# A change to a kernel

A Trainium2 kernel in raw Bass. Each change is traced through the code before it is run; then its result is given, and at the end why.

## The inputs

From the reference program:

~~~python
kernel_name = 'mk_adaln_attn_ffn_d1_seqx_r4_608ff7'
~~~

The reference program's inputs, by name, type and shape:

~~~text
x: float32 [64, 64, 512]
itok_B_0_7: int32 [64]
itok_B_0_6: int32 [64]
L0_cond_weights: float32 [8, 64, 64]
L0_attn_Wq: float32 [512, 2048]
L0_attn_Wk: float32 [512, 2048]
L0_attn_Wv: float32 [512, 2048]
L0_attn_Wb: float32 [512, 16]
L0_attn_bb: float32 [16]
L0_attn_Wg: float32 [512, 2048]
L0_attn_Wo: float32 [2048, 512]
L0_attn_qconv_w: float32 [2048, 4]
L0_attn_qconv_b: float32 [2048]
L0_attn_kconv_w: float32 [2048, 4]
L0_attn_kconv_b: float32 [2048]
L0_attn_qn_w: float32 [128]
L0_attn_qn_b: float32 [128]
L0_attn_kn_w: float32 [128]
L0_attn_kn_b: float32 [128]
L0_cond2_W: float32 [512, 512]
L0_cond2_A: float32 [8, 16, 512]
L0_cond2_Bm: float32 [8, 512, 16]
L0_cond2_scalings: float32 [8]
L0_ffn_weight: float32 [512, 512]
L0_ffn_bias: float32 [512]
~~~

## The kernel

This version passes the check below. Parts that the changes do not touch are left out, as marked.

~~~python
from contextlib import ExitStack
import concourse.bass as bass
from concourse import mybir
F32 = mybir.dt.float32
F32R = mybir.dt.float32r
BF16 = mybir.dt.bfloat16
I32 = mybir.dt.int32
ALU = mybir.AluOpType
ACT = mybir.ActivationFunctionType
AX = mybir.AxisListType
P = 128
LN_EPS = 1e-5
# ... lines 13 to 45 left out
def adaln_attn_ffn(nc, x, subjects, adapters, cond_w, Wq, Wk, Wv, Wb, bb, Wg, Wo, qconv_w, qconv_b,
                   kconv_w, kconv_b, qn_w, qn_b, kn_w, kn_b, W2, A2, B2, scalings, ffn_w, ffn_b, out):
    B, L, D = x.shape
    H = Wb.shape[1]
# ... lines 50 to 52 left out
    GROUP = 512
    GROUPS = TOK // GROUP
    HT = GROUP // P
    ROWS = GROUP // L
    SET = 4
    SETS = H // SET
    UNITS = GROUPS * H
    HALF = GROUP // 2
# ... lines 61 to 64 left out
    SLOTS = UNITS + 11
# ... lines 66 to 71 left out
    keep_rows = nc.dram_tensor("keep_rows", [H, TOK], F32).ap()
    parts = {n: nc.dram_tensor(f"parts_{n}", [H, P, 2, 512], F32).ap() for n in "qkgvo"}
    parts_w2 = nc.dram_tensor("parts_w2", [KC, P, 2, 512], F32).ap()
    gamma_row = nc.dram_tensor("gamma_row", [D], F32).ap()
    with ExitStack() as ctx:
        def sb(name, shape, dt=F32):
            return ctx.enter_context(nc.sbuf_tensor(name, shape, dt))
        def bank(name):
            return ctx.enter_context(nc.psum_tensor(name, [P, 512], F32))
        def sem(name):
            return ctx.enter_context(nc.semaphore(name))
        w_both = {n: sb(f"w{n}", [P, 2, KC, P], F32R) for n in "qkg"}
        w_big = {n: sb(f"w{n}", [P, 2, KC, D], F32R) for n in "ov"}
        ht_hi, ht_lo = sb("ht_hi", [P, KC, GROUP], F32R), sb("ht_lo", [P, KC, GROUP], F32R)
        v = sb("v", [P, 2, HT, D])
        og_hi, og_lo = sb("og_hi", [P, OG_RING, GROUP], F32R), sb("og_lo", [P, OG_RING, GROUP], F32R)
        acc = sb("acc", [P, 2, HT, D])
        y = {n: sb(f"y_{n}", [P, GROUP]) for n in "qk"}
        s_hi = {n: sb(f"s_hi_{n}", [P, GROUP], F32R) for n in "qk"}
        s_lo = {n: sb(f"s_lo_{n}", [P, GROUP], F32R) for n in "qk"}
# ... lines 92 to 98 stand in the diff
        rows_b = sb("rows_b", [P, 2, D])
        gamma_b, bias_b = rows_b[:, 0, :], rows_b[:, 1, :]
        raw = rows_b
        tern = sb("tern", [P, KC, D], BF16)
        xq, xqt = sb("xq", [P, 2, D], BF16), sb("xqt", [P, 2, D], BF16)
        hb = sb("hb", [P, 2, D])
        a_hi, a_lo = sb("a_hi", [P, KC, P], F32R), sb("a_lo", [P, KC, P], F32R)
        b_hi, b_lo = sb("b_hi", [P, D], F32R), sb("b_lo", [P, D], F32R)
        xam = sb("xam", [P, HALF])
        xam_hi, xam_lo = sb("xam_hi", [P, HALF], F32R), sb("xam_lo", [P, HALF], F32R)
        x2_hi, x2_lo = sb("x2_hi", [P, KC, HALF], F32R), sb("x2_lo", [P, KC, HALF], F32R)
        wb = sb("wb", [P, 2 * KC * H + P - H], F32R)
        ident = sb("ident", [P, P])
        ident_bf = sb("ident_bf", [P, P], BF16)
# ... lines 113 to 119 stand in the diff
        ad_scale = sb("ad_scale", [P, B])
        subj_row = sb("subj_row", [1, B], I32)
# ... lines 122 to 129 stand in the diff
        var = bank("var")
# ... lines 131 to 151 stand in the diff
        def tiles_at(U, at):
            g, h = divmod(U, H)
            if h not in SLOT_TILES:
                return []
            return [(kind, (g + d) * SETS + s if s is not None else g + d, t)
                    for kind, d, s, t in SLOT_TILES[h][at] if 0 <= g + d < GROUPS]
        ring_order = [("cond", 0, t) for t in range(HT)]
        for U in range(SLOTS):
            ring_order += [t for at in range(2) for t in tiles_at(U, at) if t[0] not in NO_BANK]
            if 0 <= U - 3 < UNITS:
                ring_order.append(("pv", U - 3, 0))
        ring_no = {t: n for n, t in enumerate(ring_order)}
        def ring_bank(kind, n, t):
            return ring[ring_no[kind, n, t] % 2]
        def made(kind, n, t=0):
            no = ring_no[kind, n, t]
            return S[f"ring_mm{no % 2}"], no // 2 + 1
        def taken(kind, n, t=0):
            no = ring_no[kind, n, t]
            return S[f"ring_free{no % 2}"], no // 2 + 1
# ... lines 172 to 181 left out
        split_no = {b: n for n, b in enumerate(split_order)}
# ... lines 183 to 206 left out
        def _(sp):
# ... lines 208 to 219 left out
                sp.dma_start(acc[:, g % 2], x_rows[g].rearrange("i p d -> p i d")).then_inc(S["x_in"], 16)
            def load_cond(g):
                if g:
                    sp.wait_ge(*made("cond", g - 1, HT - 1))
                for b in range(ROWS):
                    subj = sp.value_load(subj_row[0:1, bass.ds(g * ROWS + b, 1)], min_val=0, max_val=cond_w.shape[0] - 1)
                    at = L * (b % 2)
                    sp.dma_start(cond_pair[at:at + L, b // 2, at:at + L], cond_w[subj]).then_inc(S["cond_in"], 16)
            def load_head(name, u):
                sp.wait_ge(S[f"proj_{name}"], u)
                if u == H:
                    sp.wait_ge(S[f"saved_{name}"], 16 * H)
                sp.dma_start(block_both(name, u % H), parts[name][u % H]).then_inc(S[f"w{name}_in"], 16)
            def load_keep(u):
                g, h = divmod(u, H)
                if h == 0:
                    sp.wait_ge(S["keep_out"], 16 * (g + 1))
                if u > 1:
                    sp.wait_ge(S["scanned"], u - 1)
                rows = keep_rows[h:h + 1, g * GROUP:(g + 1) * GROUP].rearrange("o (i b t) -> o b i t", b=2, t=L)
# ... lines 240 to 245 stand in the diff
                    if s == SETS:
                        sp.wait_ge(S["saved_v"], 16 * H)
                n = (s % SETS) * SET + part
                sp.dma_start(block_both("v", n), parts["v"][n]).then_inc(S["wv_in"], 16)
            def load_o(s, part):
                if part == 0:
                    if s % SETS:
                        sp.wait_ge(*made("o", s - 1, HT - 1))
                    else:
                        sp.wait_ge(*made("h", s // SETS - 1, HT - 1))
                n = (s % SETS) * SET + part
                sp.dma_start(block_both("o", n), parts["o"][n]).then_inc(S["wo_in"], 16)
            def load_w2(g, part):
                if part == 0:
                    sp.wait_ge(*made("o", SETS * g + SETS - 1, HT - 1))
                    if g == 0:
                        sp.wait_ge(S["saved_o"], 16 * H)
                        sp.wait_ge(S["w2_out"], 64)
                sp.dma_start(block_both("o", part), parts_w2[part]).then_inc(S["wo_in"], 16)
            for b in split_order[:RAW_SLOTS]:
# ... lines 266 to 278 left out
            for i, (cw, cb) in enumerate(((qconv_w, qconv_b), (kconv_w, kconv_b))):
# ... lines 280 to 285 left out
            sp.dma_start(ad_src[:, 0:B].bitcast(I32), adapters.rearrange("(o b) -> o b", o=1).broadcast_to([P, B])
                         ).then_inc(S["setup_in"], 16)
            sp.dma_start(ad_src[:, 64:65], scalings.rearrange("(n o u) -> n o u", o=1, u=1).broadcast_to([NAD, RANK, 1])
# ... lines 289 to 291 left out
            sp.wait_ge(S["setup_dve"], SETUP_GAMMA)
            sp.dma_start(gamma_row.rearrange("(t p) -> p t", p=P), st[:, 1, :]).then_inc(S["gamma_out"], 16)
            sp.wait_ge(S["setup_dve"], SETUP_W2)
            for k in range(KC):
                sp.dma_start(parts_w2[k], block_both("o", k)).then_inc(S["w2_out"], 16)
            for U in range(SLOTS):
# ... lines 298 to 313 left out
                    for b in blocks:
                        load_raw(b)
                    if U == H + 2:
                        for b in split_order[-RAW_SLOTS:]:
                            sp.wait_ge(S["w_split"], split_no[b] + 1)
                            save(*b)
                if H <= U + 1 < UNITS:
                    load_head("q", U + 1)
                    load_head("k", U + 1)
                if 0 <= U - 1 < UNITS:
                    load_keep(U - 1)
                if h == 0 and g < GROUPS:
                    sp.wait_ge(S["keep_done"], 2 * g + 2)
                    sp.dma_start(keep_rows[:, g * GROUP:(g + 1) * GROUP], hb[0:H, 0, :]).then_inc(S["keep_out"], 16)
                if h == 4 and g == 1:
                    sp.wait_ge(S["w_split"], len(split_order))
                    sp.wait_ge(S["gamma_out"], 16)
                    sp.dma_start(gamma_b, gamma_row.rearrange("(o d) -> o d", o=1).broadcast_to([P, D])).then_inc(S["rows_in"], 16)
                    sp.dma_start(bias_b, ffn_b.rearrange("(o d) -> o d", o=1).broadcast_to([P, D])).then_inc(S["rows_in"], 16)
# ... lines 333 to 338 stand in the diff
                    for t in range(2):
                        sp.wait_ge(*taken("f", g - 1, t))
                        sp.dma_start(out_rows[g - 1, t], acc[:, (g - 1) % 2, t, :]).then_inc(S["out_done"], 16)
                if h == 10 and g >= 1:
                    for t in range(2, 4):
                        sp.wait_ge(*taken("f", g - 1, t))
                        sp.dma_start(out_rows[g - 1, t], acc[:, (g - 1) % 2, t, :]).then_inc(S["out_done"], 16)
                if h == 12 and g + 1 < GROUPS:
                    load_x(g + 1)
                    load_cond(g + 1)
            sp.wait_ge(S["out_done"], 16 * HT * GROUPS)
        @block.gpsimd
        def _(pool):
            G = nc.gpsimd
            pool.memset(ident[:], 0.0).then_inc(S["setup_pool"], 1)
            pool.memset(cond_pair[:], 0.0).then_inc(S["setup_pool"], 1)
            pool.memset(wb[:].bitcast(F32), 0.0).then_inc(S["setup_pool"], 1)
            pool.memset(eps_ln[:], LN_EPS).then_inc(S["setup_pool"], 1)
            pool.wait_ge(S["setup_pool"], 1)
            pool.affine_select(out=ident[:], in_=ident[:], compare_op=ALU.not_equal, fill=1.0, base=0,
# ... lines 359 to 368 left out
            def split_lo(block_):
# ... lines 370 to 373 left out
                G.tensor_tensor(lo, raw_slot(name, no), hi.bitcast(F32), ALU.subtract).then_inc(S["w_split"], 1)
            def silu_hi(x_, u):
# ... lines 376 to 378 left out
                G.tensor_scalar(s_hi[x_][:], y[x_][:], 1.0, 0.0, ALU.mult, ALU.add).then_inc(S[f"shi_{x_}"], 1)
            def gated_lo(u):
                pool.wait_ge(S["oghi"], u + 1)
                G.tensor_tensor(og_lo[:, u % OG_RING, :], gt[:, u % GT_RING, :], og_hi[:, u % OG_RING, :].bitcast(F32),
                                ALU.subtract).then_inc(S["oglo"], 1)
            def affine(u):
                for x_ in "qk":
                    pool.wait_ge(S[f"n_{x_}"], u + 1)
                    c = c_[x_][:, u % C_RING, :]
                    G.tensor_scalar(c, c, ln[x_][:, 2:3], ln[x_][:, 1:2], ALU.mult, ALU.add).then_inc(S[f"aff_{x_}"], 1)
            def add_bias(g, t):
# ... lines 390 to 393 left out
                G.tensor_tensor(a, a, bias_b, ALU.add).then_inc(S["biased"], 1)
            for b in split_blocks(-1):
                split_lo(b)
            for U in range(SLOTS):
                g, h = divmod(U, H)
                blocks = split_blocks(U) if U < H + 3 else []
                if 0 <= U - 4 < UNITS:
                    gated_lo(U - 4)
                if U < UNITS:
                    silu_hi("q", U)
                for b in blocks:
                    if b[0] in "qvo":
                        split_lo(b)
                if U < UNITS:
                    silu_hi("k", U)
                for b in blocks:
                    if b[0] in "kg":
                        split_lo(b)
                if 0 <= U - 2 < UNITS:
                    affine(U - 2)
                if h in (5, 6) and g >= 1:
                    for t in (2 * (h - 5), 2 * (h - 5) + 1):
                        add_bias(g - 1, t)
        @block.vector
        def _(dve):
            V = nc.vector
            count = [0]
            def step(ins):
                count[0] += 1
# ... lines 423 to 429 stand in the diff
            for t in range(HT):
# ... lines 431 to 441 stand in the diff
            step(V.tensor_tensor(wb_pairs[:, :, 1, :], wb_raw, wb_pairs[:, :, 0, :].bitcast(F32), ALU.subtract))
            dve.wait_ge(S["setup_in"], 16 * SETUP_LOADS)
            for n in "qk":
                step(V.tensor_scalar(ln[n][:, 2:3], ln[n][:, 0:1], -0.5, None, ALU.mult))
            hot = st[:, 2:4, :].rearrange("p a b -> p (a b)")
            step(V.tensor_reduce(st[:, 4, 0:1], hot, AX.X, ALU.add))
            step(V.tensor_copy(ad_scale[:], ad_src[:, 0:B].bitcast(I32)))
            step(V.tensor_scalar(ad_scale[:], ad_scale[:], st[:, 4, 0:1], ad_src[:, 64:65], ALU.is_equal, ALU.mult))
            dve.wait_ge(S["setup_act"], 4)
            step(V.tensor_scalar(st[:, 1, :], st[:, 0, :], 1.0 / D, None, ALU.mult))
            assert count[0] == SETUP_GAMMA
            step(V.tensor_scalar(st[:, 5, :], st[:, 1, :], FFN_EPS, None, ALU.add))
            step(V.reciprocal(st[:, 6, :], st[:, 5, :]))
            for t in range(KC):
                f = w2_src[:, 1, t, :]
                step(V.tensor_scalar(f, f, st[:, 6, t:t + 1], ROUND, ALU.mult, ALU.add))
            for t in range(KC):
                f = w2_src[:, 1, t, :]
                step(V.tensor_scalar(f, f, ROUND, 1.0, ALU.subtract, ALU.min))
            for t in range(KC):
                step(V.tensor_scalar((xqt, xq)[t // 2][:, t % 2, :], w2_src[:, 1, t, :], -1.0, None, ALU.max))
            assert count[0] == SETUP_TERN
            for k in range(KC):
                dve.wait_ge(S["setup_pe"], k + 1)
                bank_ = (pj_a, pj_b, cen["q"], cen["k"])[k]
                step(V.tensor_copy(w_big["o"][:, 0, k, :], bank_[:]))
                step(V.tensor_tensor(w_big["o"][:, 1, k, :], bank_[:], w_big["o"][:, 0, k, :].bitcast(F32), ALU.subtract))
            assert count[0] == SETUP_W2
            dve.wait_ge(S["setup_pe"], 5)
            a_rows = [a[:].rearrange("p k c -> p (k c)") for a in (a_hi, a_lo)]
            step(V.tensor_copy(a_rows[0], var[:]))
            step(V.tensor_tensor(a_rows[1], var[:], a_rows[0].bitcast(F32), ALU.subtract))
            dve.wait_ge(S["setup_pe"], 6)
            step(V.tensor_copy(b_hi[:], m0[:]))
            step(V.tensor_tensor(b_lo[:], m0[:], b_hi[:].bitcast(F32), ALU.subtract))
            for t in range(KC):
                dve.wait_ge(S["setup_pe"], 7 + t)
                step(V.tensor_copy(tern[:, :, t * P:(t + 1) * P],
                                   (ring[0], ring[1], pj_a, pj_b)[t][:].bitcast(BF16)[:, 0:D]
                                   .rearrange("p (k c) -> p k c", k=KC)))
            assert count[0] == SETUP_DVE, count[0]
            def cond_lo(g, t):
                dve.wait_ge(S["ht_hi"], g * HT + t + 1)
                V.tensor_tensor(ht_lo[:, :, t * P:(t + 1) * P],
                                ring_bank("cond", g, t)[:].rearrange("p (k c) -> p k c", k=KC),
                                ht_hi[:, :, t * P:(t + 1) * P].bitcast(F32), ALU.subtract).then_inc(taken_sem("cond", g, t), 1)
            def keep_row(g):
# ... lines 489 to 491 left out
                row = hb[0:H, 0, :]
                V.tensor_scalar(row, hb[0:H, 1, :], -1.0, 1.0, ALU.mult, ALU.add).then_inc(S["keep_done"], 1)
                dve.wait_ge(S["keep_done"], 2 * g + 1)
                V.memset(rows8(row)[:, :, 0:1], 0.0).then_inc(S["keep_done"], 1)
# ... lines 496 to 499 left out
            def scale_v(s, t):
# ... lines 501 to 505 left out
                bt = beta_tok[:, t, h0:h0 + SET].rearrange("p (h o) -> p h o", o=1).broadcast_to([P, SET, P])
                V.tensor_tensor(v[:, s % 2, t, :].rearrange("p (h c) -> p h c", h=SET),
                                ring_bank("v", s, t)[:].rearrange("p (h c) -> p h c", h=SET), bt, ALU.mult
                                ).then_inc(taken_sem("v", s, t), 1)
            def accumulate(s, t):
                dve.wait_ge(*made("o", s, t))
                a = acc[:, s // SETS % 2, t, :]
                V.tensor_tensor(a, a, ring_bank("o", s, t)[:], ALU.add).then_inc(taken_sem("o", s, t), 1)
            def x2_low(g, t):
                dve.wait_ge(S["x2_hi"], g * HT + t + 1)
                cols = slice(t % 2 * P, t % 2 * P + P)
                V.tensor_tensor(x2_lo[:, :, cols], ring_bank("x2", g, t)[:].rearrange("p (k c) -> p k c", k=KC),
                                x2_hi[:, :, cols].bitcast(F32), ALU.subtract).then_inc(taken_sem("x2", g, t), 1)
            def adapt(g, i):
# ... lines 520 to 522 left out
                V.tensor_tensor(rows8(xam[:]), rows8(ring_bank("xa", g, i)[:, 0:HALF]), sc.broadcast_to([P, HROWS, L]),
                                ALU.mult).then_inc(taken_sem("xa", g, i), 1)
# ... lines 525 to 529 left out
                V.tensor_tensor(xam_lo[:], xam[:], xam_hi[:].bitcast(F32), ALU.subtract).then_inc(S["xam_lo"], 1)
            def row_scales(g, p):
# ... lines 532 to 537 left out
                for t in (2 * p, 2 * p + 1):
                    dve.wait_ge(*taken("h", g, t))
                    V.tensor_reduce(st[:, 1, t:t + 1], hb[:, t % 2, :], AX.X, ALU.max,
                                    apply_absolute_value=True).then_inc(S["absmax"], 1)
                dve.wait_ge(S["absmax"], HT * g + 2 * p + 2)
                small(V.tensor_scalar(st[:, 2, pair], st[:, 0, pair], 1.0 / D, FFN_EPS, ALU.mult, ALU.add))
                dve.wait_ge(S["row_seed"], PAIRS * g + p + 1)
                small(V.tensor_tensor(st[:, 4, pair], st[:, 3, pair], st[:, 3, pair], ALU.mult))
                small(V.tensor_tensor(st[:, 4, pair], st[:, 4, pair], st[:, 2, pair], ALU.mult))
                small(V.tensor_scalar(st[:, 4, pair], st[:, 4, pair], -0.5, 1.5, ALU.mult, ALU.add))
                small(V.tensor_tensor(st[:, 5, pair], st[:, 4, pair], st[:, 3, pair], ALU.mult))
                xs = st[:, 8, pair]
                small(V.tensor_tensor(st[:, 6, pair], st[:, 1, pair], st[:, 5, pair], ALU.mult))
                small(V.tensor_scalar(xs, st[:, 6, pair], 1.0 / QB, None, ALU.mult))
                small(V.tensor_scalar(st[:, 6, pair], xs, FFN_EPS, None, ALU.add))
                small(V.reciprocal(st[:, 7, pair], st[:, 6, pair]))
                small(V.tensor_tensor(st[:, 7, pair], st[:, 7, pair], st[:, 5, pair], ALU.mult))
                assert k[0] == SMALL
            def quantize(g, t):
                no = HT * g + t + 1
                a = hb[:, t % 2, :]
                V.tensor_scalar(a, a, st[:, 7, t:t + 1], QB, ALU.mult, ALU.min).then_inc(S["qa"], 1)
                dve.wait_ge(S["qa"], no)
                V.tensor_scalar(a, a, -QB, ROUND, ALU.max, ALU.add).then_inc(S["qb"], 1)
# ... lines 562 to 564 left out
                elif g:
                    dve.wait_ge(*made("xqt", g - 1, t + 2))
                V.tensor_scalar(xq[:, t % 2, :], a, ROUND, None, ALU.subtract).then_inc(S["quant"], 1)
            def scale_out(g, t):
# ... lines 569 to 572 left out
                V.scalar_tensor_tensor(out=bank_[:], in0=bank_[:], scalar=st[:, 8, t:t + 1], in1=gamma_b,
                                       op0=ALU.mult, op1=ALU.mult).then_inc(S["scaled"], 1)
# ... lines 575 to 577 left out
                V.tensor_tensor(a, a, bank_[:], ALU.add).then_inc(taken_sem("f", g, t), 1)
            def take(U, at):
                for kind, n, t in tiles_at(U, at):
                    if kind == "cond":
                        cond_lo(n, t)
                    elif kind == "z":
                        keep_row(n)
                    elif kind == "bt":
                        beta_columns(n)
                    elif kind == "v":
                        scale_v(n, t)
                    elif kind == "o":
                        accumulate(n, t)
                    elif kind == "x2":
                        x2_low(n, t)
                    elif kind == "xa":
                        adapt(n, t)
                    elif kind == "small":
                        row_scales(n, t)
                    elif kind == "quant":
                        quantize(n, t)
                    elif kind == "f":
                        scale_out(n, t)
            def scan(u):
# ... lines 602 to 604 left out
                V.tensor_tensor_scan(decay[:], keep[:, u % 2, :], ident_in[:].rearrange("p a b -> p (a b)"),
                                     0.0, ALU.mult, ALU.add).then_inc(S["scanned"], 1)
            def taps(x_, u):
                i, h = "qk".index(x_), u % H
                dve.wait_ge(S[f"tap0_{x_}"], u + 1)
                yy, pp = rows8(y[x_][:]), rows8(pj[x_][:])
                for k in range(1, 4):
                    if k > 1:
                        dve.wait_ge(S[f"tap_{x_}"], 3 * u + k - 1)
                    V.scalar_tensor_tensor(out=yy[:, :, k:], in0=pp[:, :, :L - k], scalar=conv[:, i, h, 3 - k:4 - k],
                                           in1=yy[:, :, k:], op0=ALU.mult, op1=ALU.add).then_inc(S[f"tap_{x_}"], 1)
            def silu_lo(x_, u):
                dve.wait_ge(S[f"shi_{x_}"], u + 1)
                if u:
                    dve.wait_ge(S[f"cen_{x_}"], u)
                V.tensor_tensor(s_lo[x_][:], y[x_][:], s_hi[x_][:].bitcast(F32), ALU.subtract).then_inc(S[f"slo_{x_}"], 1)
            def newton(m):
                dve.wait_ge(S["seed"], m + 1)
                V.scalar_tensor_tensor(out=var[:], in0=var[:], scalar=LN_EPS, in1=rstd[:], op0=ALU.add, op1=ALU.mult
                                       ).then_inc(S["newton_a"], 1)
                dve.wait_ge(S["newton_a"], m + 1)
                V.tensor_tensor(var[:], var[:], rstd[:], ALU.mult).then_inc(S["newton_b"], 1)
# ... lines 627 to 642 stand in the diff
                V.tensor_tensor(decay[:], m0[:, 0:HALF], decay[:], ALU.mult).then_inc(S["weighed"], 1)
            def gate_out(u):
                dve.wait_ge(*made("pv", u))
                dve.wait_ge(S["gated"], u + 1)
                t = gt[:, u % GT_RING, :]
                for b, bank_ in enumerate((ring_bank("pv", u, 0), m0)):
                    th = even_odd(t, b)
                    V.tensor_tensor(th, bank_[:, 0:HALF].rearrange("p (i t) -> p i t", t=L), th, ALU.mult
                                    ).then_inc((taken_sem("pv", u), S["og_odd"])[b], 1)
            for t in range(HT):
                cond_lo(0, t)
            for U in range(SLOTS):
                if 0 <= U - 3 < UNITS:
# ... lines 656 to 675 stand in the diff
                if 0 <= U - 3 < UNITS:
                    gate_out(U - 3)
        @block.scalar
        def _(act):
            A = nc.scalar
            act.wait_ge(S["dense_in"], 32)
            for t in range(KC):
                A.activation(junk[t], w2_src[:, 1, t, :], ACT.Abs, accum_out=st[:, 0, t:t + 1]).then_inc(S["setup_act"], 1)
            def split_hi(block_):
                name, n = block_
                no = split_no[block_]
                act.wait_ge(S[f"raw_in{no % RAW_SLOTS}"], 16 * (no // RAW_SLOTS + 1))
                if name in "qkg":
                    if n:
                        act.wait_ge(S[f"proj_{name}"], n)
                        act.wait_ge(S[f"saved_{name}"], 16 * n)
                else:
                    if n >= SET:
                        act.wait_ge(*made(name, n // SET - 1, HT - 1))
                        act.wait_ge(S[f"saved_{name}"], 16 * (n // SET * SET))
                    elif name == "o":
                        act.wait_ge(S["w2_out"], 64)
                A.activation(block_tile(name, n)[0], raw_slot(name, no), ACT.Identity).then_inc(S["w_hi_done"], 1)
            def cond_hi(g, t):
                act.wait_ge(*made("cond", g, t))
                A.activation(ht_hi[:, :, t * P:(t + 1) * P],
                             ring_bank("cond", g, t)[:].rearrange("p (k c) -> p k c", k=KC), ACT.Identity
                             ).then_inc(S["ht_hi"], 1)
            def beta_rows(g):
# ... lines 705 to 709 left out
                A.activation(hb[0:H, 1, :], ring_bank("z", g, 0)[0:H, :], ACT.Sigmoid, bias=bb_col[:]
                             ).then_inc(taken_sem("z", g), 1)
            def x2_high(g, t):
# ... lines 713 to 715 left out
                elif g:
                    act.wait_ge(*made("h", g - 1, t + 2))
                A.activation(x2_hi[:, :, t % 2 * P:t % 2 * P + P],
                             ring_bank("x2", g, t)[:].rearrange("p (k c) -> p k c", k=KC), ACT.Identity
                             ).then_inc(S["x2_hi"], 1)
            def dense_out(g, t):
# ... lines 722 to 731 left out
                A.activation(hb[:, t % 2, :], bank_[:], ACT.Square, accum_out=st[:, 0, t:t + 1]).then_inc(S["ssq"], 1)
                act.wait_ge(S["ssq"], HT * g + t + 1)
                A.activation(hb[:, t % 2, :], bank_[:], ACT.Identity).then_inc(taken_sem("h", g, t), 1)
            def row_seed(g, p):
                pair = slice(2 * p, 2 * p + 2)
                act.wait_ge(S["small"], SMALL * (PAIRS * g + p) + 1)
                A.activation(st[:, 3, pair], st[:, 2, pair], ACT.Abs_reciprocal_sqrt).then_inc(S["row_seed"], 1)
            def turned(g, t):
                act.wait_ge(*made("xqt", g, t))
                if t > 1:
                    act.wait_ge(*made("f", g, t - 2))
                elif g:
                    act.wait_ge(*made("f", g - 1, t + 2))
                A.activation(xqt[:, t % 2, :], ring_bank("xqt", g, t)[:].bitcast(BF16)[:, 0:D], ACT.Identity
                             ).then_inc(taken_sem("xqt", g, t), 1)
            def take(U, at):
                for kind, n, t in tiles_at(U, at):
                    if kind == "cond":
                        cond_hi(n, t)
                    elif kind == "z":
                        beta_rows(n)
                    elif kind == "x2":
                        x2_high(n, t)
                    elif kind == "h":
                        dense_out(n, t)
                    elif kind == "small":
                        row_seed(n, t)
                    elif kind == "xqt":
                        turned(n, t)
# ... lines 761 to 767 stand in the diff
                    act.wait_ge(S["scores"], u - C_RING + 1)
                A.activation(c_[x_][:, u % C_RING, :], cen[x_][:], ACT.Identity).then_inc(S[f"cc_{x_}"], 1)
            def first_tap(x_, u):
                i, h = "qk".index(x_), u % H
                act.wait_ge(S[f"proj_{x_}"], u + 1)
                if u:
                    act.wait_ge(S[f"slo_{x_}"], u)
                A.activation(y[x_][:], pj[x_][:], ACT.Identity, scale=conv[:, i, h, 3:4], bias=conv[:, i, h, 4:5]
                             ).then_inc(S[f"tap0_{x_}"], 1)
            def silu(x_, u):
                act.wait_ge(S[f"tap_{x_}"], 3 * u + 3)
                A.activation(y[x_][:], y[x_][:], ACT.Silu).then_inc(S[f"silu_{x_}"], 1)
# ... lines 780 to 792 stand in the diff
                    act.wait_ge(S["oglo"], u - GT_RING + 1)
                A.activation(gt[:, u % GT_RING, :], pj["g"][:], ACT.Silu).then_inc(S["gated"], 1)
            def gated_hi(u):
                act.wait_ge(*taken("pv", u))
                act.wait_ge(S["og_odd"], u + 1)
                if u >= OG_RING:
                    act.wait_ge(*made("o", (u - OG_RING) // SET, HT - 1))
                A.activation(og_hi[:, u % OG_RING, :], gt[:, u % GT_RING, :], ACT.Identity).then_inc(S["oghi"], 1)
            for b in split_blocks(-1):
                split_hi(b)
            for t in range(HT):
                cond_hi(0, t)
            for U in range(SLOTS):
                blocks = split_blocks(U) if U < H + 3 else []
                if 0 <= U - 1 < UNITS:
                    squares("q", U - 1)
                    squares("k", U - 1)
                    keep_centred("q", U - 1)
                    keep_centred("k", U - 1)
                if U < UNITS:
# ... lines 813 to 818 stand in the diff
                    if b[0] == "q":
# ... lines 820 to 835 stand in the diff
                if U < UNITS:
                    gate(U)
                for b in blocks:
                    if b[0] == "g":
                        split_hi(b)
                take(U, 1)
        @block.tensor
        def _(pe):
            T = nc.tensor
            def three(psum, pairs, start=True, stop=True):
                last = None
                for n, (lh, ll, rh, rl) in enumerate(pairs):
                    for m, (a, b) in enumerate(((lh, rh), (lh, rl), (ll, rh))):
                        last = T.matmul(psum, a, b, start=start and n == 0 and m == 0,
                                        stop=stop and n == len(pairs) - 1 and m == 2)
                return last
            pe.wait_ge(S["dense_in"], 32)
            pe.wait_ge(S["setup_in"], 16 * SETUP_LOADS)
            pe.wait_ge(S["setup_dve"], 3)
            for k in range(KC):
                for t in range(KC):
                    mm = T.transpose((pj_a, pj_b, cen["q"], cen["k"])[k][:, t * P:(t + 1) * P],
                                     w2_src[:, 0, t, k * P:(k + 1) * P], ident[:])
                mm.then_inc(S["setup_pe"], 1)
            for k in range(KC):
                mm = T.transpose(var[:, k * P:(k + 1) * P], a_src[:, k * P:(k + 1) * P], ident[:])
            mm.then_inc(S["setup_pe"], 1)
            for k in range(KC):
                mm = T.transpose(m0[:, k * P:(k + 1) * P], b_src[:, k * P:(k + 1) * P], ident[:])
            mm.then_inc(S["setup_pe"], 1)
            pe.wait_ge(S["setup_dve"], SETUP_TERN)
            for t in range(KC):
                if t == 2:
                    pe.wait_ge(S["setup_dve"], SETUP_TERN + 4)
                src = (xqt, xq)[t // 2][:, t % 2, :]
                for k in range(KC):
                    mm = T.transpose((ring[0], ring[1], pj_a, pj_b)[t][:].bitcast(BF16)[:, k * P:(k + 1) * P],
                                     src[:, k * P:(k + 1) * P], ident_bf[:])
                mm.then_inc(S["setup_pe"], 1)
            pe.wait_ge(S["setup_dve"], SETUP_DVE)
# ... lines 876 to 879 left out
            def make_cond(g, t):
# ... lines 881 to 884 left out
                for k in range(KC):
                    mm = T.matmul(ring_bank("cond", g, t)[:, k * P:(k + 1) * P], acc[:, g % 2, t, k * P:(k + 1) * P],
# ... lines 887 to 894 left out
            def make_beta_columns(g):
                pe.wait_ge(*taken("z", g))
                free_bank("bt", g)
                for i in range(HT):
                    mm = T.transpose(ring_bank("bt", g, 0)[:, i * H:(i + 1) * H], hb[0:H, 1, i * P:(i + 1) * P],
                                     ident[0:H, 0:H])
# ... lines 901 to 923 left out
            def turn_x2(g, t):
                pe.wait_ge(*taken("o", SETS * g + SETS - 1, t))
                free_bank("x2", g, t)
                for k in range(KC):
                    mm = T.transpose(ring_bank("x2", g, t)[:, k * P:(k + 1) * P], acc[:, g % 2, t, k * P:(k + 1) * P], ident[:])
# ... lines 929 to 944 left out
            def turn_xq(g, t):
                pe.wait_ge(S["quant"], HT * g + t + 1)
                free_bank("xqt", g, t)
                for k in range(KC):
                    mm = T.transpose(ring_bank("xqt", g, t)[:].bitcast(BF16)[:, k * P:(k + 1) * P],
                                     xq[:, t % 2, k * P:(k + 1) * P], ident_bf[:])
                mm.then_inc(made_sem("xqt", g, t), 1)
            def ffn(g, t):
                pe.wait_ge(*taken("xqt", g, t))
                free_bank("f", g, t)
                for k in range(KC):
                    mm = T.matmul(ring_bank("f", g, t)[:], xqt[:, t % 2, k * P:(k + 1) * P], tern[:, k, :],
                                  start=(k == 0), stop=(k == KC - 1))
                mm.then_inc(made_sem("f", g, t), 1)
            def make(U, at):
                for kind, n, t in tiles_at(U, at):
                    if kind == "cond":
                        make_cond(n, t)
                    elif kind == "z":
                        make_z(n)
                    elif kind == "bt":
                        make_beta_columns(n)
                    elif kind == "v":
                        make_v(n, t)
                    elif kind == "o":
                        make_o(n, t)
                    elif kind == "x2":
                        turn_x2(n, t)
                    elif kind == "xa":
                        adapter_down(n, t)
                    elif kind == "h":
                        dense(n, t)
                    elif kind == "xqt":
                        turn_xq(n, t)
                    elif kind == "f":
                        ffn(n, t)
            def project(x_, u):
                if u < H:
                    pe.wait_ge(S["w_split"], split_no[x_, u] + 1)
                else:
                    pe.wait_ge(S[f"w{x_}_in"], 16 * (u - H + 1))
                if u % H == 0:
                    pe.wait_ge(*taken("cond", u // H, HT - 1))
                if x_ == "q" and u:
# ... lines 989 to 996 stand in the diff
                three(pj[x_][:], [(w[:, 0, k, :], w[:, 1, k, :], ht_hi[:, k, :], ht_lo[:, k, :]) for k in range(KC)]
                      ).then_inc(S[f"proj_{x_}"], 1)
            def variance(m):
# ... lines 1000 to 1026 stand in the diff
                pe.wait_ge(S["aff_q"], u + 1)
                pe.wait_ge(S["aff_k"], u + 1)
                if u:
                    pe.wait_ge(S["og_odd"], u)
                cq, ck = (c_[x_][:, u % C_RING, :] for x_ in "qk")
                for b in range(ROWS):
                    cols, at = slice(b * L, (b + 1) * L), L * (b % 2)
                    mm = T.matmul(m0[at:at + L, b // 2 * L:(b // 2 + 1) * L], ck[:, cols], cq[:, cols], start=True, stop=True)
                mm.then_inc(S["scores"], 1)
            def attend(u):
                s, j = divmod(u, SET)
                pe.wait_ge(S["weighed"], u + 1)
                pe.wait_ge(*taken("v", s, HT - 1))
                free_bank("pv", u)
                for b in range(ROWS):
                    at, cols = L * (b % 2), slice(b // 2 * L, (b // 2 + 1) * L)
                    mm = T.matmul((ring_bank("pv", u, 0), m0)[b % 2][:, cols], v[at:at + L, s % 2, b // 2, j * P:(j + 1) * P],
                                  decay[at:at + L, cols], start=True, stop=True)
                mm.then_inc(made_sem("pv", u), 1)
            for t in range(HT):
                make_cond(0, t)
# ... lines 1048 to 1066 stand in the diff
                    centre("q", U)
                    centre("k", U)
_INS = ['x', 'itok_B_0_7', 'itok_B_0_6', 'L0_cond_weights', 'L0_attn_Wq', 'L0_attn_Wk', 'L0_attn_Wv',
        'L0_attn_Wb', 'L0_attn_bb', 'L0_attn_Wg', 'L0_attn_Wo', 'L0_attn_qconv_w', 'L0_attn_qconv_b',
        'L0_attn_kconv_w', 'L0_attn_kconv_b', 'L0_attn_qn_w', 'L0_attn_qn_b', 'L0_attn_kn_w', 'L0_attn_kn_b',
        'L0_cond2_W', 'L0_cond2_A', 'L0_cond2_Bm', 'L0_cond2_scalings', 'L0_ffn_weight', 'L0_ffn_bias']
_OUTS = [((64, 64, 512), 'float32')]
def kernel(**inputs):
    import numpy as _np
    import concourse.bacc as _bacc
    from concourse import mybir as _mybir
    from concourse.bass_utils import run_bass_kernel_spmd as _run
    nc = _bacc.Bacc("TRN2", target_bir_lowering=False, num_devices=1)
    arrays, args = {}, []
    for name in _INS:
        a = _np.ascontiguousarray(inputs[name])
        arrays[f"in_{name}_dram"] = a
        args.append(nc.dram_tensor(f"in_{name}_dram", a.shape, _mybir.dt.from_np(a.dtype), kind="ExternalInput").ap())
    for i, (shape, dtype) in enumerate(_OUTS):
        dt = _mybir.dt.from_np(_np.dtype(dtype))
# ... lines 1087 to 1090 left out
~~~

## The check

Each version is built for the chip and then run in the instruction-level simulator with its race detector on. The run must end, and the outputs must be finite and agree with the reference within bounds. A version can fail by a data race, a semaphore race, a deadlock, NaN or inf, wrong values, a read of memory that it has not written, or a refusal by the build. The simulator fills memory that was never written with NaN and refuses most reads of bytes that still belong to an earlier tile.

## Change 1, to the kernel above

~~~diff
--- before.py
+++ after.py
@@ -92,7 +92,6 @@
         c_ = {n: sb(f"c_{n}", [P, C_RING, GROUP]) for n in "qk"}
         sq = {n: sb(f"sq_{n}", [P, 2, GROUP]) for n in "qk"}
         rstd = sb("rstd", [P, GROUP])
-        r_parts = sb("r_parts", [P, GROUP], F32R)
         keep = sb("keep", [P, 2, HALF])
         decay = sb("decay", [P, HALF])
         gt = sb("gt", [P, GT_RING, GROUP])
@@ -113,7 +112,6 @@
         ident_in = sb("ident_in", [P, HT, L])
         center = sb("center", [P, P], F32R)
         mean = sb("mean", [P, 32])
-        pick = sb("pick", [P, 4, P], F32R)
         conv = sb("conv", [P, 2, H, 5])
         ln = {"q": sb("ln_q", [P, 3]), "k": sb("ln_k", [P, 3])}
         bb_col = sb("bb_col", [H, 1])
@@ -122,8 +120,6 @@
         cond_pair = sb("cond_pair", [P, HT, P])
         beta_tok = sb("beta_tok", [P, HT, H])
         eps_ln = sb("eps_ln", [P, 1])
-        is_low = sb("is_low", [P, 1])
-        signs = sb("signs", [P, 4, 1])
         st = sb("st", [P, 12, HT])
         pj_a, pj_b = bank("pj_a"), bank("pj_b")
         cen = {"q": bank("cen_q"), "k": bank("cen_k")}
@@ -131,21 +127,19 @@
         m0 = bank("m0")
         ring = [bank("ring0"), bank("ring1")]
         pj = {"q": pj_a, "k": pj_b, "g": pj_a}
-        bc_banks = [{"q": var, "k": pj_b}, cen]
         w2_src = v
         a_src, b_src, ad_src = c_["q"][:, 0, :], c_["k"][:, 0, :], y["q"]
         wb_raw = y["k"][:, 0:KC * H].rearrange("p (k c) -> p k c", k=KC)
         junk = [gt[:, t, :] for t in range(KC)]
-        ones = sq["q"][:, 0, 0:P]
         SETUP_LOADS = 1 + KC + 4 + 4 + 1 + 2
-        SETUP_GAMMA, SETUP_TERN, SETUP_W2, SETUP_DVE = 26, 40, 48, 56
+        SETUP_GAMMA, SETUP_TERN, SETUP_W2, SETUP_DVE = 19, 33, 41, 49
         names = """setup_in dense_in subj_in wb_in gamma_out w2_out setup_pool setup_dve setup_act setup_pe
             x_in cond_in raw_in0 raw_in1 keep_out keep_in0 keep_in1 rows_in out_done
             saved_q saved_k saved_g saved_v saved_o wq_in wk_in wg_in wv_in wo_in
             w_hi_done w_split ring_mm0 ring_mm1 ring_free0 ring_free1
-            proj_q proj_k proj_g cen_q cen_k var scores bc_q bc_k weighed
+            proj_q proj_k proj_g cen_q cen_k var scores r_out r_in_q0 r_in_k0 r_in_q1 r_in_k1 weighed
             tap0_q tap0_k tap_q tap_k silu_q silu_k shi_q shi_k slo_q slo_k gated
-            sq_q sq_k cc_q cc_k seed newton_a newton_b rr r_hi r_split n_q n_k aff_q aff_k
+            sq_q sq_k cc_q cc_k seed newton_a newton_b rr n_q n_k aff_q aff_k
             scanned og_odd oghi oglo ht_hi beta_done keep_done x2_hi xam_mul xam_hi xam_lo ssq absmax small
             row_seed qa qb quant biased scaled""".split()
         S = {n: sem(n) for n in names}
@@ -240,6 +234,12 @@
                 for b in range(2):
                     sp.dma_start(keep[b * L:(b + 1) * L, u % 2, :].rearrange("p (i t) -> p i t", t=L),
                                  rows[:, b].broadcast_to([L, HT, L])).then_inc(S[f"keep_in{u % 2}"], 16)
+            def load_rstd(m):
+                sp.wait_ge(S["rr"], m + 1)
+                for j in range(4):
+                    x_ = "qk"[j % 2]
+                    row = rstd[32 * j:32 * j + 1, :].rearrange("p (o n) -> p o n", o=1)
+                    sp.dma_start(sq[x_][:, j // 2, :], row.broadcast_to([1, P, GROUP])).then_inc(S[f"r_in_{x_}{j // 2}"], 16)
             def load_v(s, part):
                 if part == 0:
                     sp.wait_ge(*made("v", s - 1, HT - 1))
@@ -333,6 +333,8 @@
                 if h == 8 and 1 <= g < GROUPS:
                     for part in range(SET):
                         load_o(g * SETS, part)
+                if U % 2 == 0 and 2 <= U <= UNITS:
+                    load_rstd(U // 2 - 1)
                 if H <= U + 1 < UNITS:
                     load_head("g", U + 1)
                 if h == 9 and g >= 1:
@@ -423,7 +425,6 @@
                 ins.then_inc(S["setup_dve"], 1)
                 dve.wait_ge(S["setup_dve"], count[0])
             dve.wait_ge(S["setup_pool"], 8)
-            by32 = ident[:].rearrange("p (a b) -> p a b", b=32)
             step(V.tensor_scalar(mean[:], ident[:, 0:32], 0.0, 1.0 / P, ALU.mult, ALU.add))
             step(V.tensor_scalar(center[:], ident[:], -1.0 / P, None, ALU.add))
             step(V.tensor_copy(ident_bf[:], ident[:]))
@@ -431,11 +432,6 @@
                 for b in range(2):
                     half = slice(b * L, (b + 1) * L)
                     step(V.tensor_copy(ident_in[half, t, :], ident[half, half]))
-            step(V.tensor_tensor(signs[:], by32[:, :, 1:2], by32[:, :, 0:1], ALU.subtract))
-            step(V.tensor_reduce(is_low[:], by32[:, :, 1], AX.X, ALU.add))
-            step(V.tensor_scalar(ones, ident[:], 0.0, 1.0, ALU.mult, ALU.add))
-            for j in range(4):
-                step(V.tensor_scalar(pick[:, j, :], ones, signs[:, j, :], 0.0, ALU.mult, ALU.add))
             dve.wait_ge(S["wb_in"], 16)
             wb_pairs = wb[:, 0:2 * KC * H].rearrange("p (k t c) -> p k t c", k=KC, t=2)
             step(V.tensor_copy(wb_pairs[:, :, 0, :], wb_raw))
@@ -627,16 +623,12 @@
                 dve.wait_ge(S["newton_b"], m + 1)
                 V.scalar_tensor_tensor(out=rstd[:], in0=var[:], scalar=3.0, in1=rstd[:], op0=ALU.subtract, op1=ALU.mult
                                        ).then_inc(S["rr"], 1)
-            def split_rstd(m):
-                dve.wait_ge(S["r_hi"], m + 1)
-                V.scalar_tensor_tensor(out=r_parts[:], in0=rstd[:], scalar=is_low[:], in1=r_parts[:].bitcast(F32),
-                                       op0=ALU.mult, op1=ALU.subtract).then_inc(S["r_split"], 1)
             def normalise(u):
                 for x_ in "qk":
-                    dve.wait_ge(S[f"bc_{x_}"], u + 1)
+                    dve.wait_ge(S[f"r_in_{x_}{u % 2}"], 16 * (u // 2 + 1))
                     dve.wait_ge(S[f"cc_{x_}"], u + 1)
                     c = c_[x_][:, u % C_RING, :]
-                    V.tensor_tensor(c, c, bc_banks[u % 2][x_][:], ALU.mult).then_inc(S[f"n_{x_}"], 1)
+                    V.tensor_tensor(c, c, sq[x_][:, u % 2, :], ALU.mult).then_inc(S[f"n_{x_}"], 1)
             def weigh(u):
                 dve.wait_ge(S["scores"], u + 1)
                 dve.wait_ge(S["scanned"], u + 1)
@@ -656,20 +648,19 @@
                     scan(U - 3)
                 if U < UNITS:
                     taps("q", U)
+                if U % 2 == 0 and 2 <= U <= UNITS:
+                    newton(U // 2 - 1)
+                if U < UNITS:
                     taps("k", U)
                 if U % 2 and 0 <= U - 2 < UNITS:
                     normalise(U - 2)
                 if U < UNITS:
                     silu_lo("q", U)
                 take(U, 0)
-                if U % 2 == 0 and 2 <= U <= UNITS:
-                    newton(U // 2 - 1)
                 if 0 <= U - 3 < UNITS:
                     weigh(U - 3)
                 if U < UNITS:
                     silu_lo("k", U)
-                if U % 2 == 0 and 2 <= U <= UNITS:
-                    split_rstd(U // 2 - 1)
                 take(U, 1)
                 if U % 2 == 0 and 2 <= U <= UNITS:
                     normalise(U - 2)
@@ -761,7 +752,7 @@
             def squares(x_, u):
                 act.wait_ge(S[f"cen_{x_}"], u + 1)
                 if u > 1:
-                    act.wait_ge(S["var"], u // 2)
+                    act.wait_ge(S[f"n_{x_}"], u - 1)
                 A.activation(sq[x_][:, u % 2, :], cen[x_][:], ACT.Square).then_inc(S[f"sq_{x_}"], 1)
             def keep_centred(x_, u):
                 if u >= C_RING:
@@ -780,13 +771,9 @@
             def seed(m):
                 act.wait_ge(S["var"], m + 1)
                 if m:
-                    act.wait_ge(S["r_split"], m)
+                    for j in range(4):
+                        act.wait_ge(S[f"r_in_{'qk'[j % 2]}{j // 2}"], 16 * m)
                 A.activation(rstd[:], var[:], ACT.Abs_reciprocal_sqrt, bias=eps_ln[:]).then_inc(S["seed"], 1)
-            def rstd_hi(m):
-                act.wait_ge(S["rr"], m + 1)
-                if m:
-                    act.wait_ge(S["bc_k"], 2 * m)
-                A.activation(r_parts[:], rstd[:], ACT.Identity).then_inc(S["r_hi"], 1)
             def gate(u):
                 act.wait_ge(S["proj_g"], u + 1)
                 if u >= GT_RING:
@@ -813,6 +800,8 @@
                     first_tap("q", U)
                 if 0 <= U - 4 < UNITS:
                     gated_hi(U - 4)
+                if U % 2 == 0 and 2 <= U <= UNITS:
+                    seed(U // 2 - 1)
                 if U < UNITS:
                     first_tap("k", U)
                 for b in blocks:
@@ -820,16 +809,12 @@
                         split_hi(b)
                 if U < UNITS:
                     silu("q", U)
-                if U % 2 == 0 and 2 <= U <= UNITS:
-                    seed(U // 2 - 1)
                 take(U, 0)
                 for b in blocks:
                     if b[0] in "vo":
                         split_hi(b)
                 if U < UNITS:
                     silu("k", U)
-                if U % 2 == 0 and 2 <= U <= UNITS:
-                    rstd_hi(U // 2 - 1)
                 for b in blocks:
                     if b[0] == "k":
                         split_hi(b)
@@ -989,8 +974,6 @@
                     pe.wait_ge(S["gated"], u)
                 elif x_ == "k" and u:
                     pe.wait_ge(S["tap_k"], 3 * u)
-                    if u % 2 and u > 2:
-                        pe.wait_ge(S["n_k"], u - 2)
                 elif x_ == "g":
                     pe.wait_ge(S["tap_q"], 3 * u + 3)
                 w = w_both[x_]
@@ -1000,27 +983,15 @@
                 pe.wait_ge(S["sq_q"], 2 * m + 2)
                 pe.wait_ge(S["sq_k"], 2 * m + 2)
                 if m:
-                    pe.wait_ge(S["n_q"], 2 * m - 1)
+                    pe.wait_ge(S["rr"], m)
                 for j in range(4):
                     mm = T.matmul(var[32 * j:32 * j + 32, :], mean[:], sq["qk"[j % 2]][:, j // 2, :], start=True, stop=True)
                 mm.then_inc(S["var"], 1)
-            def spread(u):
-                pe.wait_ge(S["r_split"], u // 2 + 1)
-                for i, x_ in enumerate("qk"):
-                    if u % 2:
-                        pe.wait_ge(S[f"sq_{x_}"], min(u + 2, UNITS))
-                        pe.wait_ge(S[f"cc_{x_}"], min(u + 2, UNITS))
-                    elif x_ == "k":
-                        pe.wait_ge(S["tap_k"], 3 * min(u + 3, UNITS))
-                    T.matmul(bc_banks[u % 2][x_][:], pick[:, 2 * (u % 2) + i, :], r_parts[:], start=True, stop=True
-                             ).then_inc(S[f"bc_{x_}"], 1)
             def centre(x_, u):
                 pe.wait_ge(S[f"slo_{x_}"], u + 1)
                 if u:
                     pe.wait_ge(S[f"cc_{x_}"], u)
                     pe.wait_ge(S[f"sq_{x_}"], u)
-                if u % 2 and u > 2:
-                    pe.wait_ge(S[f"n_{x_}"], u - 1)
                 T.matmul(cen[x_][:], center[:], s_hi[x_][:], start=True, stop=False)
                 T.matmul(cen[x_][:], center[:], s_lo[x_][:], start=False, stop=True).then_inc(S[f"cen_{x_}"], 1)
             def score(u):
@@ -1048,19 +1019,16 @@
             for U in range(SLOTS):
                 if U < UNITS:
                     project("q", U)
-                    project("k", U)
                 if U % 2 == 0 and 2 <= U <= UNITS:
                     variance(U // 2 - 1)
-                if U % 2 and 0 <= U - 2 < UNITS:
-                    spread(U - 2)
+                if U < UNITS:
+                    project("k", U)
                 make(U, 0)
                 if 0 <= U - 3 < UNITS:
                     score(U - 3)
                 if U < UNITS:
                     project("g", U)
                 make(U, 1)
-                if U % 2 == 0 and 2 <= U <= UNITS:
-                    spread(U - 2)
                 if 0 <= U - 3 < UNITS:
                     attend(U - 3)
                 if U < UNITS:
~~~

### Trace

1. Hunks in diff order.
 - Allocations: `r_parts`, `pick`, `is_low`, `signs`, `bc_banks` and `ones` go. Setup constants become 19, 33, 41, 49. Semaphores `bc_*`, `r_hi`, `r_split` go; `r_out` and four `r_in_*` arrive.
 - SP: new `load_rstd(m)`, four DMAs from `rstd` rows 0, 32, 64, 96 into `sq`, called before `load_head("g", U + 1)`.
 - DVE: seven setup steps and `split_rstd` go; `normalise` multiplies by `sq`; `newton` moves between `taps("q")` and `taps("k")`.
 - ACT: `squares` waits on `n_x`; `seed` waits on `r_in_*` and moves before `first_tap("k")`; `rstd_hi` goes.
 - PE: `spread` and its bank waits go; `variance` waits `rr` and moves before `project("k")`.

2. Setup count. Removed steps are signs 1, is_low 1, ones 1, pick 4, which is 7. 26-7=19, 40-7=33, 48-7=41, 56-7=49. PE's early `wait_ge(S["setup_dve"], 3)` still covers mean, center and ident_bf, the first three steps. The listed names come to 91 semaphores. `r_out` is neither waited on nor incremented. SBUF use only falls.

3. Is the value the same? Old: partition 32j of `r_parts` held -hi, 32j+1 held rstd-hi, and signs were -1 and +1, so the product was hi+lo = rstd. New: the raw fp32 row. The factor -2 from `(var - 3) * rstd` remains and `ln * -0.5` still cancels it. Rows: `variance` puts `sq["qk"[j % 2]][:, j // 2, :]` in rows 32j..32j+31, and `load_rstd` returns row 32j to that same tile. j=2 is q of the odd unit, and `normalise` of an odd u reads `sq["q"][:, 1]`. The mapping is right.

4. Is the DMA legal? Source is `[1, 1, 512]` broadcast to `[1, 128, 512]`: one partition, step 0, then 512 contiguous. Destination is `[128, 512]`. The ranks differ, but each side has 65536 elements; the setup load of `scalings` already pairs `[NAD, RANK, 1]` with `ad_src[:, 64:65]`, so unequal ranks build. The Trainium skill's DMA page forbids a later SBUF dim that steps whole partitions or runs past the row, and allows a source to repeat. Step 0 does neither. Both sides are fp32, so SP needs no cast.

5. Are `sq` reads by PE finished before the DMA overwrites them? `variance(m)` increments `var`; `seed(m)` waits `var >= m+1`; `newton` waits `seed`, then gives `rr`; `load_rstd` waits `rr >= m+1`. The chain covers all four matmuls, since the increment is on the last and matmuls complete in order. Squares 2m and 2m+1 precede through `sq_q`, `sq_k >= 2m+2`.

6. Who overwrites `sq` next? `squares(x_, u)` for u>1 waits `n_x >= u-1`. At u=2 that is 1: `normalise(0)` is done, and it waited `r_in_x0 >= 16`. At u=3 it is 2: `normalise(1)` waited `r_in_x1 >= 16`. At u=64 it is 63, so unit 62 is done. Both the DMA write and the DVE read are covered.

7. `rstd` reuse: `seed(m)` waits all four semaphores at 16*m, that is all reads of load m-1. DMA m+1 on one semaphore cannot be issued before seed(m+1), which waits 16(m+1). So a semaphore never has two DMAs in flight, the hazard the Trainium skill's DMA page warns of. `normalise` waits 16*(u//2+1): 16 for units 0 and 1, 32 for 2 and 3.

8. PSUM. `var` no longer holds a broadcast. `variance(m)` waits `rr >= m`, whose increment follows the last read of `var` by newton(m-1). `cen` is read only by squares and keep_centred, and `centre` still waits `cc` and `sq` at u. `pj_b` is read only by first_tap and taps of k, and `project` waits `tap_k >= 3u`. The removed `n_k` waits guarded only the broadcasts.

9. Does the new order deadlock? Slot 2: PE project q(2), then variance(0), which needs ACT squares(1) at the start of ACT slot 2, fed by centre(1) at the end of PE slot 1. ACT: squares, first_tap q(2), seed(0). DVE: taps q(2), newton(0), taps k(2). SP: load_rstd(0). DVE's `normalise(0)` ends slot 2. Slot 3: ACT squares(2) needs n>=1, done. `normalise(1)` follows taps k(3), its data coming from the same load.
 Slot 4: seed(1) needs all four at 16, delivered by load_rstd(0). Squares(3) needs n>=2, from slot 3.
 Middle, slot 64: squares(63) needs n>=62, unit 61, normalised in slot 63.

10. Can SP be stuck before `load_rstd` on something behind `normalise(U-2)`? On DVE only `normalise` and gate_out(U-3) come after take(U,1) in an even slot. SP's earlier waits are `proj_q/k >= U+1` (PE slot U), `scanned >= U-2` (start of DVE slot U), raw and weight waits, and at h==0 `keep_done >= 2g+2`. keep_row(g) must run no later than take in slot 16g, taking H as 16; were it in the next slot there would be a cycle. SLOT_TILES is left out, so its place is not visible. SP placing the wait at h==0 fits a z tile in that same slot, which precedes normalise. At h==8, load_o waits for dense tiles of PE, with the same condition.

11. At U = H+2 SP waits for the last `w_split`. Pool does its splits before `affine(U-2)`, and ACT's splits stand before `take(U, 1)`, none needing `normalise(U-2)`. `score(U-3)` needs unit U-3, which is odd there and normalised in slot U-1. No cycle. Out-waits at h==10 stand after load_rstd, with its next call at h==12.

12. Tail with UNITS even, say 128: U=128 runs variance(63), seed, newton and load_rstd(63). normalise(126) runs in slot 128 and normalise(127) in 129 at 16*64. SLOTS is UNITS+11, so both run. `normalise` has two SBUF inputs, both from partition 0, so the quadrant hang does not arise.

13. Weighing. No printed access lacks an order, values match, and the instruction forms are legal. The riskiest new access is the DMA into `sq`, closed by `rr` in front and by `n_x >= u - 1` behind. The residue is the left-out slot table and acceptance of the one-partition broadcast source. The forecast is a pass.

Verdict before the run: it passes the check (chance of passing: 84 in 100).

### Result

The version passed the check. It also gave the right result on a Trainium2 chip.

## Why change 1 passed

A near version failed with a semaphore race:

~~~text
SemaphoreRace: DVE (I-4999) waits for semaphore $143 r_in_q >= 16, which can be met by SP (I-247) (incremented it to 16) and also by SP (I-249) (incremented it to 32): on hardware the wait may pass after either.
~~~

From that version to this one:

~~~diff
--- before.py
+++ after.py
@@ -138,5 +138,5 @@
             saved_q saved_k saved_g saved_v saved_o wq_in wk_in wg_in wv_in wo_in
             w_hi_done w_split ring_mm0 ring_mm1 ring_free0 ring_free1
-            proj_q proj_k proj_g cen_q cen_k var scores r_out r_in_q r_in_k weighed
+            proj_q proj_k proj_g cen_q cen_k var scores r_out r_in_q0 r_in_k0 r_in_q1 r_in_k1 weighed
             tap0_q tap0_k tap_q tap_k silu_q silu_k shi_q shi_k slo_q slo_k gated
             sq_q sq_k cc_q cc_k seed newton_a newton_b rr n_q n_k aff_q aff_k
@@ -240,5 +240,5 @@
                     x_ = "qk"[j % 2]
                     row = rstd[32 * j:32 * j + 1, :].rearrange("p (o n) -> p o n", o=1)
-                    sp.dma_start(sq[x_][:, j // 2, :], row.broadcast_to([1, P, GROUP])).then_inc(S[f"r_in_{x_}"], 16)
+                    sp.dma_start(sq[x_][:, j // 2, :], row.broadcast_to([1, P, GROUP])).then_inc(S[f"r_in_{x_}{j // 2}"], 16)
             def load_v(s, part):
                 if part == 0:
@@ -626,5 +626,5 @@
             def normalise(u):
                 for x_ in "qk":
-                    dve.wait_ge(S[f"r_in_{x_}"], 16 * (u + 1))
+                    dve.wait_ge(S[f"r_in_{x_}{u % 2}"], 16 * (u // 2 + 1))
                     dve.wait_ge(S[f"cc_{x_}"], u + 1)
                     c = c_[x_][:, u % C_RING, :]
@@ -772,6 +772,6 @@
                 act.wait_ge(S["var"], m + 1)
                 if m:
-                    act.wait_ge(S["r_in_q"], 32 * m)
-                    act.wait_ge(S["r_in_k"], 32 * m)
+                    for j in range(4):
+                        act.wait_ge(S[f"r_in_{'qk'[j % 2]}{j // 2}"], 16 * m)
                 A.activation(rstd[:], var[:], ACT.Abs_reciprocal_sqrt, bias=eps_ln[:]).then_inc(S["seed"], 1)
             def gate(u):
~~~

The riskiest part is the readiness of `sq[x_][:, j // 2, :]`. `load_rstd` issues four DMAs back to back, with no wait between j=0 and j=2, which are both for q.

Each now has its own semaphore. `normalise` waits `S[f"r_in_{x_}{u % 2}"]` at `16 * (u // 2 + 1)`, so even and odd units watch different DMAs. `seed(m)` waits all four at `16 * m`, and the next load needs `rr`, which follows that seed. So one semaphore never has two DMAs in flight. The same seed wait protects `rstd` until its four rows have been read. `n_x >= u - 1` keeps `squares` off unread factors, and `rr` holds the DMAs until `variance` has read the squares.

The near version used one `r_in_q` for j=0 and j=2. The message names DVE (I-4999) waiting for 16, which SP (I-247) or SP (I-249) can meet. `normalise(0)` with `16 * (u + 1)` is likely the wait, and j=0 and j=2 likely the pair. The deciding rule is in the message and agrees with the Trainium skill's DMA page: engines finish independently, so increments of two DMAs in flight can together reach 16 before the first has landed. DVE could then multiply by stale squares. The near version's behaviour on a chip is not run.

The trace in hindsight. The forecast was right. Step 7 decided it: one DMA per semaphore in flight, with `seed(m)` at 16*m and units 0 and 1 both waiting for 16 on different semaphores. Step 6 closed the overwrite side.

Step 8 is false twice. "`cen` is read only by squares and keep_centred" and "`pj_b` is read only by first_tap and taps of k": the setup `tensor_copy` and subtract over `(pj_a, pj_b, cen["q"], cen["k"])[k]` read them too, and `pj_b` again for `tern`. PE's wait for `SETUP_DVE` covers those reads.

The count of 91 semaphores, 7 removed steps and 65536 elements recount correctly. Step 10 rested on the left-out SLOT_TILES. The result settles the absence of a cycle there and the acceptance of the broadcast source in step 4.

To carry over. When a change replaces an on-chip broadcast by several DMAs issued back to back, check that each separately awaited DMA has its own semaphore, and that its next use is issued only after a wait for its full previous count.
